# Start-up order of the weight splits, and the first group's three-way key split moved to the vector engine

A Trainium2 kernel in raw Bass, reviewed for correctness before it was run.

## The reference

~~~python
import numpy as np
import jax
import jax.numpy as jnp
def _softmax(x, axis=-1):
    return jax.nn.softmax(x, axis=axis)
def _gelu(x):
    return jax.nn.gelu(x, approximate=True)
def _silu(x):
    return jax.nn.silu(x)
def _sigmoid(x):
    return jax.nn.sigmoid(x)
def _layernorm(x, axis=-1, eps=1e-05):
    m = jnp.mean(x, axis=axis, keepdims=True)
    v = jnp.var(x, axis=axis, keepdims=True)
    return (x - m) / jnp.sqrt(v + eps)
def _scatter_add(tgt, idx, src, axis=0):
    return tgt.at[idx].add(src)
def _segment_sum(src, seg, n):
    return jax.ops.segment_sum(src, seg, n)
kernel_name = 'mk_xattn_ffn_d1_seqx_r4_735e3a'
def setup_inputs(seed: int=0):
    np.random.seed(seed)
    _w = jnp.asarray
    def _rec_inputs():
        import jax
        import jax.numpy as jnp
        _rk = jax.random.key(seed)
        x = 0.0002417 + 0.9998 * jax.random.normal(jax.random.fold_in(_rk, 1), (64, 128, 256), jnp.float32)
        _lenS = 128 - jax.random.randint(jax.random.fold_in(_rk, 7), (64,), 0, max(1, 128 // 4) + 1, jnp.int32)
        _lenS2 = 128 - jax.random.randint(jax.random.fold_in(_rk, 8), (64,), 0, max(1, 128 // 4) + 1, jnp.int32)
        _ctx_1024P = jax.random.normal(jax.random.fold_in(_rk, 11), (64, 16, 256), jnp.float32)
        _ctx_1024c = jax.random.dirichlet(jax.random.fold_in(_rk, 511), 0.3 * jnp.ones((16,), jnp.float32), (64, 128))
        _ctx_1024t = jnp.einsum('bsk,bkd->bsd', _ctx_1024c, _ctx_1024P)
        _ctx_1024t = _ctx_1024t * jax.lax.rsqrt(jnp.mean(jnp.square(_ctx_1024t)) + 1e-12) * 0.953939
        ctx_1024 = 7.22013e-05 + 1.00017 * (_ctx_1024t + 0.3 * jax.random.normal(jax.random.fold_in(_rk, 611), (64, 128, 256), jnp.float32))
        _validS = jnp.arange(128)[None, :] < _lenS[:, None]
        _validS2 = jnp.arange(128)[None, :] < _lenS2[:, None]
        _causal = jnp.tril(jnp.ones((128, 128), dtype=bool))
        mask_Bx1x1xS2_if1 = jnp.where(jnp.ones((64, 1, 1, 128), dtype=bool), 1, 0).astype(jnp.int32)
        return (x, ctx_1024, mask_Bx1x1xS2_if1)
    x, ctx_1024, mask_Bx1x1xS2_if1 = _rec_inputs()
    def _L0_xattn_setup():
        import jax, jax.numpy as jnp
        import numpy as np
        EMBED = 256
        HEADS = 16
        HEAD_DIM = EMBED // HEADS
        key = jax.random.key(seed)
        ks = jax.random.split(key, 12)
        N, L, E = (4, 512, EMBED)
        s = 1.0 / np.sqrt(E)
        return {'values': jax.random.normal(ks[0], (N, L, E), jnp.float32), 'keys': jax.random.normal(ks[1], (N, L, E), jnp.float32), 'query': jax.random.normal(ks[2], (N, L, E), jnp.float32), 'mask': jnp.ones((N, 1, 1, L), jnp.int32), 'Wv': jax.random.normal(ks[3], (E, E), jnp.float32) * s, 'bv': jnp.zeros((E,), jnp.float32), 'Wk': jax.random.normal(ks[4], (E, E), jnp.float32) * s, 'bk': jnp.zeros((E,), jnp.float32), 'Wq': jax.random.normal(ks[5], (E, E), jnp.float32) * s, 'bq': jnp.zeros((E,), jnp.float32), 'Wo': jax.random.normal(ks[6], (E, E), jnp.float32) * s, 'bo': jnp.zeros((E,), jnp.float32)}
    _L0_xattn_all = _L0_xattn_setup()
    _L0_xattn_in = {k: v for k, v in _L0_xattn_all.items() if k in ('Wv', 'bv', 'Wk', 'bk', 'Wq', 'bq', 'Wo', 'bo')}
    del _L0_xattn_all
    def _L0_ffn_setup():
        import jax, jax.numpy as jnp
        import numpy as np
        HIDDEN = 256
        INTER = 1024
        key = jax.random.key(seed)
        k1, k2, k3, k4, k5 = jax.random.split(key, 5)
        hidden_states = jax.random.normal(k1, (4, 512, HIDDEN), dtype=jnp.float32)
        W1 = jax.random.normal(k2, (HIDDEN, INTER), dtype=jnp.float32) * (1.0 / np.sqrt(HIDDEN))
        b1 = jax.random.normal(k3, (INTER,), dtype=jnp.float32) * 0.02
        W2 = jax.random.normal(k4, (INTER, HIDDEN), dtype=jnp.float32) * (1.0 / np.sqrt(INTER))
        b2 = jax.random.normal(k5, (HIDDEN,), dtype=jnp.float32) * 0.02
        return {'hidden_states': hidden_states, 'W1': W1, 'b1': b1, 'W2': W2, 'b2': b2}
    _L0_ffn_all = _L0_ffn_setup()
    _L0_ffn_in = {k: v for k, v in _L0_ffn_all.items() if k in ('W1', 'b1', 'W2', 'b2')}
    del _L0_ffn_all
    return {'x': x, 'ctx_1024': ctx_1024, 'mask_Bx1x1xS2_if1': mask_Bx1x1xS2_if1, 'L0_xattn_Wv': _L0_xattn_in['Wv'], 'L0_xattn_bv': _L0_xattn_in['bv'], 'L0_xattn_Wk': _L0_xattn_in['Wk'], 'L0_xattn_bk': _L0_xattn_in['bk'], 'L0_xattn_Wq': _L0_xattn_in['Wq'], 'L0_xattn_bq': _L0_xattn_in['bq'], 'L0_xattn_Wo': _L0_xattn_in['Wo'], 'L0_xattn_bo': _L0_xattn_in['bo'], 'L0_ffn_W1': _L0_ffn_in['W1'], 'L0_ffn_b1': _L0_ffn_in['b1'], 'L0_ffn_W2': _L0_ffn_in['W2'], 'L0_ffn_b2': _L0_ffn_in['b2']}
def reference(x, ctx_1024, mask_Bx1x1xS2_if1, L0_xattn_Wv, L0_xattn_bv, L0_xattn_Wk, L0_xattn_bk, L0_xattn_Wq, L0_xattn_bq, L0_xattn_Wo, L0_xattn_bo, L0_ffn_W1, L0_ffn_b1, L0_ffn_W2, L0_ffn_b2):
    import jax
    import jax.numpy as jnp
    def _L0_xattn_ref(values, keys, query, mask, Wv, bv, Wk, bk, Wq, bq, Wo, bo):
        import jax, jax.numpy as jnp
        import numpy as np
        EMBED = 256
        HEADS = 16
        HEAD_DIM = EMBED // HEADS
        N, L, E = values.shape
        H, D = (HEADS, HEAD_DIM)
        v = (values @ Wv + bv).reshape(N, L, H, D)
        k = (keys @ Wk + bk).reshape(N, L, H, D)
        q = (query @ Wq + bq).reshape(N, L, H, D)
        energy = jnp.einsum('nqhd,nkhd->nhqk', q, k)
        energy = jnp.where(mask == 0, jnp.float32(-1e+20), energy)
        attn = jax.nn.softmax(energy / np.sqrt(D), axis=3)
        out = jnp.einsum('nhqk,nkhd->nqhd', attn, v).reshape(N, L, E)
        return out @ Wo + bo
    def _L0_ffn_ref(hidden_states, W1, b1, W2, b2):
        import jax, jax.numpy as jnp
        import numpy as np
        HIDDEN = 256
        INTER = 1024
        h = jax.nn.relu(jnp.einsum('bsh,hi->bsi', hidden_states, W1) + b1)
        return jnp.einsum('bsi,ih->bsh', h, W2) + b2
    x = x + _L0_xattn_ref(ctx_1024, ctx_1024, _layernorm(x, axis=-1), mask_Bx1x1xS2_if1, L0_xattn_Wv, L0_xattn_bv, L0_xattn_Wk, L0_xattn_bk, L0_xattn_Wq, L0_xattn_bq, L0_xattn_Wo, L0_xattn_bo)
    x = x + _L0_ffn_ref(_layernorm(x, axis=-1), L0_ffn_W1, L0_ffn_b1, L0_ffn_W2, L0_ffn_b2)
    return x
_drawn_inputs = setup_inputs
def setup_inputs(seed=0):
    import zlib
    import numpy as np
    out = dict(_drawn_inputs(seed))
    spreads = {'L0_xattn_bv': (0.0, 0.1),
     'L0_xattn_bk': (0.0, 0.8),
     'L0_xattn_bq': (0.0, 0.377),
     'L0_xattn_bo': (0.0, 0.1)}
    factors = {'L0_ffn_b1': 5.457, 'L0_ffn_b2': 3.912}
    for name, (base, spread) in spreads.items():
        noise = np.random.default_rng([zlib.crc32(name.encode()), seed]).standard_normal(out[name].shape)
        drawn = base * np.exp(spread * noise) if base else spread * noise
        out[name] = jnp.asarray(drawn.astype(out[name].dtype))
    for name, factor in factors.items():
        out[name] = (out[name] * factor).astype(out[name].dtype)
    return out
~~~

## The kernel before

This version passed the check below.

Parts that the change does not touch are left out, as marked.

~~~python
import numpy as np
import concourse.bass as bass
from concourse import mybir
from contextlib import ExitStack
B, S, E, HEADS, F = 64, 128, 256, 16, 1024
D = E // HEADS
P = 128
GB = 2
T = GB * S
GROUPS = B // GB
KT = E // P
FT = F // P
HH = P // D
QUADS = HEADS // 4
EPS = 1e-5
MASKED = float(np.float32(-1e20))
SCORE_SCALE = 1.0 / float(np.sqrt(D))
PAIRS = ((0, 0), (0, 1), (1, 0), (0, 2), (1, 1), (2, 0))
ROWS_PRODUCTS = len(PAIRS) * D
ROWS_MASK = ROWS_PRODUCTS + 3
ROWS_MAX = ROWS_MASK + 3
PAIR_OF_ONES = float(np.array([0x3F803F80], np.uint32).view(np.float32)[0])
def stage_lags():
    return {"N": 0, "A": 1, "B": 2, "C": 3, "G": 4, "F": 5}
LAG = stage_lags()
class Step:
    def __init__(self, pair, k, in_loop):
        self.pair, self.k, self.in_loop = pair, k, in_loop
    def has(self, stage):
        return self.in_loop or 0 <= self.k - LAG[stage] < GROUPS
    def before(self):
        return Step(self.pair, self.k - 1, self.in_loop)
    def parity(self, stage):
        return (self.k - LAG[stage]) % 2
    def group(self, stage):
        return self.pair * 2 + (self.k - LAG[stage])
    def count(self, stage, per, done):
        return self.pair * (2 * per) + (per * (self.k - LAG[stage]) + done)
    def count_alternate(self, stage, per, done):
        return self.pair * per + (per * ((self.k - LAG[stage]) // 2) + done)
def split3(value):
    parts, rest = [], np.float32(value)
# ... lines 43 to 49 left out
def build(nc, x, ctx_t, mask, wq, wk, wv, wo, w1, w2, bq, bk, bv, bo, b1, b2, out):
    fp32, f32r, bf16, i32 = mybir.dt.float32, mybir.dt.float32r, mybir.dt.bfloat16, mybir.dt.int32
    ALU, ACT, AX = mybir.AluOpType, mybir.ActivationFunctionType, mybir.AxisListType
# ... lines 53 to 56 left out
    with ctx:
        def sb(name, shape, dt=fp32):
            return ctx.enter_context(nc.sbuf_tensor(name, shape, dt))
        def sem(name):
            return ctx.enter_context(nc.semaphore(name))
        w_cols = {"wq": KT * E, "wk": KT * E, "wv": KT * E, "wo": KT * E, "w1": KT * F, "w2": FT * E}
        w_at = {n: sum(list(w_cols.values())[:i]) for i, n in enumerate(w_cols)}
        w_raw = sb("w_raw", [P, sum(w_cols.values())])
# ... lines 65 to 80 left out
        xnT_hi, xnT_lo = sb("xnT_hi", [P, KT, T], f32r), sb("xnT_lo", [P, KT, T], f32r)
        q_rest, k_rest = sb("q_rest", [P, KT, T]), sb("k_rest", [P, KT, T])
        q_parts, k_parts = sb("q_parts", [P, 3, KT, T], bf16), sb("k_parts", [P, 3, KT, T], bf16)
        q_rows = [sb(f"q_rows{i}", [P, HEADS, T], bf16) for i in range(2)]
        k_rows = [sb(f"k_rows{i}", [P, HEADS, T], bf16) for i in range(2)]
# ... lines 86 to 101 left out
        scores = [ctx.enter_context(nc.psum_tensor(f"scores{i}", [P, HEADS // 2, S], fp32)) for i in range(2)]
        attn_ps = ctx.enter_context(nc.psum_tensor("attn_ps", [P, QUADS, S], fp32))
        bank = {n: ctx.enter_context(nc.psum_tensor(f"bank_{n}", [P, 2, T], fp32)) for n in "ABC"}
# ... lines 105 to 116 left out
        q_mm, k_mm, v_mm = sem("q_mm"), sem("k_mm"), sem("v_mm")
        q_out, k_out, q_hi_done, k_hi_done = sem("q_out"), sem("k_out"), sem("q_hi_done"), sem("k_hi_done")
        q_split, k_split, v_done = sem("q_split"), sem("k_split"), sem("v_done")
        q_rows_in, k_rows_in = [sem("q_rows_in0"), sem("q_rows_in1")], [sem("k_rows_in0"), sem("k_rows_in1")]
        scores_mm, max_done, max_split, maxT_mm, max_rows_done = sem("scores_mm"), sem("max_done"), sem("max_split"), sem("maxT_mm"), sem("max_rows_done")
# ... lines 122 to 137 left out
        FILLS = [("xnT", "A", "C", xnT_lo_done, 1), ("q", "A", "B", q_out, 1), ("x2T", "G", "A", x2T_lo_done, 1),
# ... lines 139 to 141 left out
        BANK_OF = {name: bank[b] for name, _, b, _, _ in FILLS}
        def bank_free(eng, st, name):
            names = [f[0] for f in FILLS]
            me = FILLS[names.index(name)]
            here = [(st, f) for f in FILLS[:names.index(name)] if f[2] == me[2] and st.has(f[1])]
            prev, back = st, []
            while not here and not back:
                prev = prev.before()
                if not prev.in_loop and prev.k < 0:
                    return
                back = [(prev, f) for f in FILLS if f[2] == me[2] and prev.has(f[1])]
            at, f = (here or back)[-1]
            done = 1 if f[4] == 1 else int(f[0][1:]) + 1
            eng.wait_ge(f[3], at.count(f[1], f[4], done))
        def over_steps(eng, run_step):
            first = LAG["F"] + (GROUPS - LAG["F"]) % 2
            for k in range(first):
                run_step(Step(0, k, False))
            with eng.Fori(0, (GROUPS - first) // 2) as pair:
                run_step(Step(pair, first, True))
                run_step(Step(pair, first + 1, True))
            for k in range(GROUPS, GROUPS + LAG["F"]):
                run_step(Step(0, k, False))
        block = ctx.enter_context(nc.Block())
        @block.sync
        def _(sp):
            def load_weights(*names):
                for n in names:
                    w = {"wq": wq, "wk": wk, "wv": wv, "wo": wo, "w1": w1, "w2": w2}[n]
                    sp.dma_start(w_raw[:, w_at[n]:w_at[n] + w_cols[n]], w).then_inc(w_loaded[n], 16)
            def load_group(st):
                group, par = st.group("N"), st.parity("N")
                if st.in_loop or st.k > 1:
                    alone(sp, sp_passed, xn_done, st.count("A", GB, 0))
                    alone(sp, sp_passed, ctx_lo_done, st.count("A", 1, 0))
                    alone(sp, sp_passed, keep_done, st.count("A", 1, 0))
                    alone(sp, sp_passed, mask_parts_done, st.count("A", 1, 0))
                sp.dma_start(x_in[par][:, :, :], x_g[group]).then_inc(x_loaded[par], 16)
                if not st.in_loop and st.k == 0:
                    load_weights("wq", "wk")
                sp.dma_start(ctx_in[par][:, :, :], ctx_t[group]).then_inc(ctx_loaded[par], 16)
                sp.dma_start(mask_in[par][:, :], mask_g[group].to_broadcast((P, T))).then_inc(mask_loaded[par], 16)
            load_group(Step(0, 0, False))
            for t, v in ((bq_col, bq), (bk_col, bk), (b1_col, b1)):
                sp.dma_start(t[:, :], v).then_inc(consts_loaded, 16)
            for t, v in ((bv_row, bv), (bo_row, bo), (b2_row, b2)):
                sp.dma_start(t[:, 0, :], v.to_broadcast((P, E))).then_inc(consts_loaded, 16)
            load_weights("wv", "wo")
            def run_step(st):
                if st.has("N") and (st.in_loop or st.k > 0):
                    load_group(st)
                if not st.in_loop and st.k == 1:
                    load_weights("w1", "w2")
                if st.has("C"):
                    alone(sp, sp_passed, x2_done, st.count("C", 1, 0))
                    sp.dma_start(x_res[:, :, :], x_g[st.group("C")]).then_inc(res_loaded, 16)
                    alone(sp, sp_passed, attn_out, st.count("C", GB, GB))
                    alone(sp, sp_passed, attn_split, st.count("C", 2, 0))
                    for half, dst in ((0, numer), (1, denom)):
                        sp.dma_start(dst[:, :, :], attn_raw[half::2, :, :]).then_inc(packed, 16)
                if st.has("F"):
                    alone(sp, sp_passed, y_done, st.count("F", 1, 1))
                    sp.dma_start(out_g[st.group("F")], x2_bias[st.parity("F")][:, :, :]).then_inc(out_stored[st.parity("F")], 16)
                if st.has("A"):
                    par = st.parity("A")
                    if st.in_loop or st.k > LAG["A"] + 1:
                        alone(sp, sp_passed, shifted_mm, st.count("B", 2 * GB, 0))
                    alone(sp, sp_passed, mask_parts_done, st.count("A", 1, 1))
                    if st.k == LAG["A"]:
                        sp.wait_ge(k_rows_set, 2)
                        sp.wait_ge(q_rows_set, 2)
                    sp.dma_start(k_rows[par][ROWS_PRODUCTS:ROWS_MASK, :, :],
                                 mask_parts[:, :].unsqueeze(1).to_broadcast((3, HEADS, T))).then_inc(k_rows_in[par], 16)
                    for which, rows, parts, rows_in, hi_done, split in (
                            (0, q_rows, q_parts, q_rows_in, q_hi_done, q_split), (1, k_rows, k_parts, k_rows_in, k_hi_done, k_split)):
                        for part in range(3):
                            if part == 0:
# ... lines 219 to 228 left out
        def _(pool):
# ... lines 230 to 235 left out
            nc.gpsimd.memset(minus_half[:, :], -0.5).then_inc(consts_set, 1)
            pool.wait_ge(consts_set, 3)
            def set_ones():
                for i in range(2):
                    nc.gpsimd.memset(v_ones[i][:, :, :, :, :], 1.0).then_inc(v_ones_set, 1)
                    pool.wait_ge(v_ones_set, i + 1)
                for i in range(2):
                    nc.gpsimd.memset(k_rows[i][ROWS_PRODUCTS:P, :, :].bitcast(fp32), PAIR_OF_ONES).then_inc(k_rows_set, 1)
                    pool.wait_ge(k_rows_set, i + 1)
            def split_in_three(st, hi_done, done, parts, rest):
                alone(pool, pool_passed, hi_done, st.count("A", 1, 1))
                nc.gpsimd.tensor_tensor(rest[:, :, :], rest[:, :, :], parts[:, 0, :, :], ALU.subtract).then_inc(done, 1)
                alone(pool, pool_passed, done, st.count("A", 3, 1))
                nc.gpsimd.tensor_scalar(parts[:, 1, :, :], rest[:, :, :], 1.0, 1.0, ALU.mult, ALU.mult).then_inc(done, 1)
                alone(pool, pool_passed, done, st.count("A", 3, 2))
                nc.gpsimd.tensor_tensor(parts[:, 2, :, :], rest[:, :, :], parts[:, 1, :, :], ALU.subtract).then_inc(done, 1)
            def run_step(st):
                if st.has("C"):
                    alone(pool, pool_passed, res_loaded, st.count("C", 16, 16))
                    if st.k == LAG["C"]:
                        pool.wait_ge(consts_loaded, 6 * 16)
                    nc.gpsimd.tensor_tensor(x_res[:, :, :], x_res[:, :, :], bo_row[:, :, :].to_broadcast((P, GB, E)),
                                            ALU.add).then_inc(res_bias, 1)
                if st.has("A"):
                    split_in_three(st, q_hi_done, q_split, q_parts, q_rest)
                    split_in_three(st, k_hi_done, k_split, k_parts, k_rest)
                if st.has("C"):
                    alone(pool, pool_passed, recip_done, st.count("C", 2, 2))
                    nc.gpsimd.tensor_tensor(numer[:, :, :], numer[:, :, :], denom[:, :, :], ALU.mult).then_inc(attn_norm, 1)
                    alone(pool, pool_passed, attn_norm, st.count("C", 1, 1))
                    alone(pool, pool_passed, o_mm, st.count("C", 1, 0))
                    nc.gpsimd.tensor_scalar(attn_hi[:, :, :], numer[:, :, :], 1.0, 1.0, ALU.mult,
                                            ALU.mult).then_inc(attn_split, 1)
                    alone(pool, pool_passed, attn_split, st.count("C", 2, 1))
                    nc.gpsimd.tensor_tensor(attn_lo[:, :, :], numer[:, :, :], attn_hi[:, :, :].bitcast(fp32),
                                            ALU.subtract).then_inc(attn_split, 1)
                if st.has("N"):
                    alone(pool, pool_passed, n_var_done, st.count("N", 1, 1))
                    nc.gpsimd.tensor_tensor(n_rstd[:, :], n_var[:, :], minus_half[:, :], ALU.pow).then_inc(n_pow, 1)
                    par = st.parity("N")
                    alone(pool, pool_passed, ctx_loaded[par], st.count_alternate("N", 16, 16))
                    alone(pool, pool_passed, v_mm, st.count("N", 1, 0))
                    nc.gpsimd.tensor_scalar(ctx_hi[:, :, :], ctx_in[par][:, :, :], 1.0, 1.0, ALU.mult,
                                            ALU.mult).then_inc(ctx_hi_done, 1)
                    alone(pool, pool_passed, ctx_hi_done, st.count("N", 1, 1))
                    nc.gpsimd.tensor_tensor(ctx_lo[:, :, :], ctx_in[par][:, :, :], ctx_hi[:, :, :].bitcast(fp32),
                                            ALU.subtract).then_inc(ctx_lo_done, 1)
                if not st.in_loop and st.k == 0:
                    set_ones()
                if st.has("C"):
                    alone(pool, pool_passed, c_var_done, st.count("C", 1, 1))
                    nc.gpsimd.tensor_tensor(c_rstd[:, :], c_var[:, :], minus_half[:, :], ALU.pow).then_inc(c_pow, 1)
                    if st.has("F"):
                        alone(pool, pool_passed, out_stored[st.parity("F")], st.count_alternate("F", 16, 16))
                    nc.gpsimd.tensor_tensor(x2_bias[st.parity("C")][:, :, :], x2[:, :, :],
                                            b2_row[:, :, :].to_broadcast((P, GB, E)), ALU.add).then_inc(x2_bias_done, 1)
            over_steps(pool, run_step)
        @block.scalar
        def _(act):
            def weights_hi(*names):
                for n in names:
                    act.wait_ge(w_loaded[n], 16)
                    nc.scalar.activation(w_hi[n][:, :], w_raw[:, w_at[n]:w_at[n] + w_cols[n]], ACT.Copy).then_inc(w_split_hi, 1)
            weights_hi("wq", "wk")
            def run_step(st):
                def transposed_hi(stage, name, mm, hi, done, used, used_count):
                    alone(act, act_passed, mm, st.count(stage, 1, 1))
                    alone(act, act_passed, used, used_count)
                    nc.scalar.activation(hi[:, :, :], BANK_OF[name][:, :, :], ACT.Copy).then_inc(done, 1)
                def max_rows_out(j):
                    alone(act, act_passed, maxT_mm, st.count("B", GB, j + 1))
                    alone(act, act_passed, max_rows_in, st.count("B", 16 * GB, 16 * j))
                    nc.scalar.activation(max_rows[:, :], max_ps, ACT.Copy).then_inc(max_rows_done, 1)
# ... lines 309 to 333 left out
                    alone(act, act_passed, f_mm, st.count("G", 1, 0))
                    nc.scalar.activation(hid_hi[:, 2 * i:2 * i + 2, :], hid[i % 3][:, :, :], ACT.Copy).then_inc(hid_hi_done, 1)
                def queries_out():
                    if st.k == LAG["A"]:
                        act.wait_ge(consts_loaded, 6 * 16)
                    alone(act, act_passed, q_mm, st.count("A", 1, 1))
                    alone(act, act_passed, q_split, st.count("A", 3, 0))
                    for t in range(KT):
                        ins = nc.scalar.activation(q_rest[:, t, :], BANK_OF["q"][:, t, :], ACT.Identity, bias=bq_col[:, t:t + 1])
                    ins.then_inc(q_out, 1)
                def queries_top():
                    alone(act, act_passed, q_out, st.count("A", 1, 1))
                    top_part(q_rest, q_parts, q_rows_in, 96, q_hi_done)
                def top_part(rest, parts, rows_in, per, done):
                    if st.in_loop or st.k > LAG["A"]:
                        last = st.before()
                        alone(act, act_passed, rows_in[last.parity("A")], last.count_alternate("A", per, per))
                    nc.scalar.activation(parts[:, 0, :, :], rest[:, :, :], ACT.Copy).then_inc(done, 1)
                if st.has("C"):
                    attn_evac("C", 1)
                if st.has("A"):
                    transposed_hi("A", "xnT", xnT_mm, xnT_hi, xnT_hi_done, q_mm, st.count("A", 1, 0))
                if st.has("B"):
                    max_rows_out(0)
                    max_rows_move(0)
                if not st.in_loop and st.k == LAG["A"]:
                    weights_hi("wv", "wo", "w1", "w2")
                if st.has("A"):
                    queries_out()
                if st.has("G"):
                    transposed_hi("G", "x2T", x2T_mm, x2T_hi, x2T_hi_done, hid_mm, st.count("G", 4, 0))
                if st.has("A"):
                    queries_top()
                if st.has("B"):
                    exps(0, 0)
                if st.has("A"):
                    alone(act, act_passed, k_out, st.count("A", 1, 1))
                    top_part(k_rest, k_parts, k_rows_in, 112, k_hi_done)
                if st.has("B"):
                    exps(0, 1)
                if st.has("G"):
                    hidden(0)
                    hidden_hi(0)
                    hidden(1)
                    hidden_hi(1)
                if st.has("B"):
                    attn_evac("B", 0)
                if st.has("G"):
                    hidden(2)
                    hidden_hi(2)
                if st.has("B"):
                    max_rows_out(1)
                if st.has("G"):
                    hidden(3)
                if st.has("B"):
                    max_rows_move(1)
                if st.has("G"):
                    hidden_hi(3)
                if st.has("B"):
                    exps(1, 0)
                    exps(1, 1)
            over_steps(act, run_step)
        @block.vector
        def _(dve):
            for n, r in enumerate((2, 1, 0)):
                if n:
                    dve.wait_ge(masked_set, n)
                nc.vector.memset(masked_part[0:r + 1, :], split3(MASKED)[r]).then_inc(masked_set, 1)
            dve.wait_ge(masked_set, 3)
            for i in range(2):
                nc.vector.memset(q_rows[i][ROWS_PRODUCTS:P, :, :].bitcast(fp32), PAIR_OF_ONES).then_inc(q_rows_set, 1)
            def weights_lo(*names):
                for n in names:
                    raw = w_raw[:, w_at[n]:w_at[n] + w_cols[n]]
                    dve.wait_ge(w_split_hi, list(w_cols).index(n) + 1)
                    nc.vector.tensor_tensor(w_lo[n][:, :], raw, w_hi[n][:, :].bitcast(fp32), ALU.subtract).then_inc(w_split, 1)
            def run_step(st):
                def statistics(stage, src, stats, mv, var, bn, ag, var_done):
                    for j in range(GB):
                        nc.vector.bn_stats(stats[:, j, :], src[:, j, :]).then_inc(bn, 1)
                    for j in range(GB):
                        alone(dve, dve_passed, bn, st.count(stage, GB, GB))
                        nc.vector.bn_aggr(mv[:, j, :], stats[:, j, :]).then_inc(ag, 1)
                    dve.wait_ge(ag, st.count(stage, GB, GB))
                    nc.vector.tensor_scalar_add(var[:, :], mv[:, :, 1], EPS).then_inc(var_done, 1)
                def normalise(stage, src, mv, rstd, pow_done, dst, done):
                    alone(dve, dve_passed, pow_done, st.count(stage, 1, 1))
                    for j in range(GB):
                        nc.vector.tensor_scalar(dst[:, j, :], src[:, j, :], mv[:, j, 0:1], rstd[:, j:j + 1],
                                                ALU.subtract, ALU.mult).then_inc(done, 1)
                def maxima(j):
                    for half in range(2):
                        alone(dve, dve_passed, scores_mm, st.count("B", 2 * GB, 2 * j + half + 1))
                        nc.vector.tensor_reduce(minus_max[:, half * 8:half * 8 + 8], scores[half][:, :, :], axis=AX.X,
                                                op=ALU.max, negate=True).then_inc(max_done, 1)
                    alone(dve, dve_passed, max_done, st.count("B", 2 * GB, 2 * j + 2))
                    alone(dve, dve_passed, maxT_mm, st.count("B", GB, j))
                    nc.vector.tensor_copy(max_parts[:, 0, :], minus_max[:, :]).then_inc(max_split, 1)
                    dve.wait_ge(max_split, st.count("B", 4 * GB, 4 * j + 1))
                    nc.vector.tensor_tensor(max_rest[:, :], minus_max[:, :], max_parts[:, 0, :], ALU.subtract).then_inc(max_split, 1)
                    dve.wait_ge(max_split, st.count("B", 4 * GB, 4 * j + 2))
                    nc.vector.tensor_copy(max_parts[:, 1, :], max_rest[:, :]).then_inc(max_split, 1)
                    dve.wait_ge(max_split, st.count("B", 4 * GB, 4 * j + 3))
                    nc.vector.tensor_tensor(max_parts[:, 2, :], max_rest[:, :], max_parts[:, 1, :], ALU.subtract).then_inc(max_split, 1)
                def transposed_lo(stage, name, hi, lo, hi_done, done):
                    alone(dve, dve_passed, hi_done, st.count(stage, 1, 1))
                    nc.vector.tensor_tensor(lo[:, :, :], BANK_OF[name][:, :, :], hi[:, :, :].bitcast(fp32),
                                            ALU.subtract).then_inc(done, 1)
                def hidden_lo(i):
                    alone(dve, dve_passed, hid_hi_done, st.count("G", 4, i + 1))
                    nc.vector.tensor_tensor(hid_lo[:, 2 * i:2 * i + 2, :], hid[i % 3][:, :, :],
                                            hid_hi[:, 2 * i:2 * i + 2, :].bitcast(fp32), ALU.subtract).then_inc(hid_lo_done, 1)
                def mask_out():
                    par = st.parity("A")
                    alone(dve, dve_passed, mask_loaded[par], st.count_alternate("A", 16, 16))
                    nc.vector.tensor_scalar(keep[:, :], mask_in[par][:, :], 0.0, None, ALU.not_equal).then_inc(keep_done, 1)
                    if st.in_loop or st.k > LAG["A"]:
                        last = st.before()
                        alone(dve, dve_passed, k_rows_in[last.parity("A")], last.count_alternate("A", 112, 112))
                    nc.vector.tensor_scalar(mask_parts[:, :], mask_in[par][0:3, :], 0.0, masked_part[:, 0:1],
                                            ALU.is_equal, ALU.mult).then_inc(mask_parts_done, 1)
                def keys_out():
                    alone(dve, dve_passed, k_mm, st.count("A", 1, 1))
                    alone(dve, dve_passed, keep_done, st.count("A", 1, 1))
                    alone(dve, dve_passed, k_split, st.count("A", 3, 0))
                    if st.k == LAG["A"]:
                        dve.wait_ge(consts_loaded, 6 * 16)
                    for t in range(KT):
                        ins = nc.vector.scalar_tensor_tensor(out=k_rest[:, t, :], in0=BANK_OF["k"][:, t, :],
                                                             scalar=bk_col[:, t:t + 1], in1=keep[:, :],
                                                             op0=ALU.add, op1=ALU.mult)
                    ins.then_inc(k_out, 1)
                def reciprocals(tile):
                    alone(dve, dve_passed, packed, st.count("C", 32, 32))
                    nc.vector.reciprocal(denom[:, tile, :], denom[:, tile, :]).then_inc(recip_done, 1)
                def values_out():
                    if st.k == LAG["A"]:
                        dve.wait_ge(v_ones_set, 2)
                    alone(dve, dve_passed, v_mm, st.count("A", 1, 1))
                    for j in range(GB):
                        ins = nc.vector.tensor_tensor(
                            v_ones[st.parity("A")][:, j, :, :, 0], BANK_OF["v"][:, j, :].rearrange("p (h d) -> p h d", d=D),
                            bv_row[:, 0, :].rearrange("p (h d) -> p h d", d=D), ALU.add)
                    ins.then_inc(v_done, 1)
                if st.has("B"):
                    maxima(0)
                if st.has("A"):
                    transposed_lo("A", "xnT", xnT_hi, xnT_lo, xnT_hi_done, xnT_lo_done)
                if st.has("G"):
                    alone(dve, dve_passed, x2T_mm, st.count("G", 1, 0))
                    normalise("G", x2, c_mv, c_rstd, c_pow, x2n, x2n_done)
                if st.has("F"):
                    alone(dve, dve_passed, f_mm, st.count("F", 1, 1))
                    alone(dve, dve_passed, x2_bias_done, st.count("F", 1, 1))
                    y = x2_bias[st.parity("F")]
                    nc.vector.tensor_tensor(y[:, :, :], BANK_OF["f"][:, :, :], y[:, :, :], ALU.add).then_inc(y_done, 1)
                if st.has("A"):
                    mask_out()
                if st.has("C"):
                    reciprocals(0)
                if st.has("G"):
                    transposed_lo("G", "x2T", x2T_hi, x2T_lo, x2T_hi_done, x2T_lo_done)
                if not st.in_loop and st.k == 1:
                    weights_lo("wv")
                if not st.in_loop and st.k == 2:
                    weights_lo("w2")
                if st.has("A"):
                    keys_out()
                if not st.in_loop and st.k == 1:
                    weights_lo("wo", "w1")
                if st.has("C"):
                    reciprocals(1)
                if st.has("N"):
                    par = st.parity("N")
                    alone(dve, dve_passed, x_loaded[par], st.count_alternate("N", 16, 16))
                    statistics("N", x_in[par], n_stats, n_mv, n_var, n_bn, n_ag, n_var_done)
                if st.has("B"):
                    maxima(1)
                if st.has("G"):
                    hidden_lo(0)
                    hidden_lo(1)
                    hidden_lo(2)
                if st.has("N"):
                    alone(dve, dve_passed, xnT_mm, st.count("N", 1, 0))
                    normalise("N", x_in[st.parity("N")], n_mv, n_rstd, n_pow, xn, xn_done)
                if st.has("G"):
                    hidden_lo(3)
                if st.has("A"):
                    values_out()
                if st.has("C"):
                    alone(dve, dve_passed, o_mm, st.count("C", 1, 1))
                    alone(dve, dve_passed, res_bias, st.count("C", 1, 1))
                    alone(dve, dve_passed, x2_bias_done, st.count("C", 1, 0))
                    nc.vector.tensor_tensor(x2[:, :, :], BANK_OF["o"][:, :, :], x_res[:, :, :], ALU.add).then_inc(x2_done, 1)
                    alone(dve, dve_passed, x2_done, st.count("C", 1, 1))
                    statistics("C", x2, c_stats, c_mv, c_var, c_bn, c_ag, c_var_done)
                if not st.in_loop and st.k == 0:
                    weights_lo("wq", "wk")
            over_steps(dve, run_step)
        @block.tensor
        def _(pe):
            w = {n: (w_hi[n][:, :].rearrange("p (k m) -> p k m", k=KT if n != "w2" else FT),
                     w_lo[n][:, :].rearrange("p (k m) -> p k m", k=KT if n != "w2" else FT)) for n in w_cols}
            def three_passes(out_ap, lhs, rhs, steps, first=True, last=True):
                runs = [(a, b, k) for k in steps for a, b in ((1, 0), (0, 1), (0, 0))]
                for n, (a, b, k) in enumerate(runs):
                    ins = nc.tensor.matmul(out_ap, lhs(a, k), rhs(b, k), start=first and n == 0,
                                           stop=last and n == len(runs) - 1)
                return ins
            def run_step(st):
                def score_rows(j, rows, done, slot_free):
                    par = st.parity("B")
                    for half in range(2):
                        slot_free(half)
                        for i in range(8):
                            h = half * 8 + i
                            ks = k_rows[par][0:rows, h, j * S:(j + 1) * S]
                            qs = q_rows[par][0:rows, h, j * S:(j + 1) * S]
                            a, b = (qs, ks) if rows == ROWS_MASK else (ks, qs)
                            ins = nc.tensor.matmul(scores[half][:, i, :], a, b, start=True, stop=True)
                        ins.then_inc(done, 1)
                def plain_scores(j):
                    if j == 0:
                        par = st.parity("B")
                        pe.wait_ge(q_rows_in[par], st.count_alternate("B", 96, 96))
                        pe.wait_ge(k_rows_in[par], st.count_alternate("B", 112, 112))
                    def slot_free(half):
                        if st.in_loop or st.k > LAG["B"] or j > 0:
                            pe.wait_ge(probs_done, st.count("B", 2 * GB, 2 * j - 1 + half))
                    score_rows(j, ROWS_MASK, scores_mm, slot_free)
# ... lines 564 to 606 left out
                def second_product(stage, j, half):
# ... lines 608 to 612 left out
                    ins = three_passes(BANK_OF["f"][:, j, :], lambda a, k: (hid_hi, hid_lo)[a][:, k, j * S:(j + 1) * S],
                                       lambda b, k: w["w2"][b][:, k, :], steps, half == 0, half == 1)
                    if j == GB - 1 and half == 1:
                        ins.then_inc(f_mm, 1)
                def first_product(i):
# ... lines 618 to 620 left out
                    for u in range(2):
                        f = 2 * i + u
                        ins = three_passes(BANK_OF[f"h{i}"][:, u, :], lambda a, k: w["w1"][a][:, k, f * P:(f + 1) * P],
                                           lambda b, k: (x2T_hi, x2T_lo)[b][:, k, :], range(KT))
                    ins.then_inc(hid_mm, 1)
# ... lines 626 to 630 left out
                if a:
                    if st.k == LAG["A"]:
                        pe.wait_ge(consts_set, 3)
                    transposes("A", "xnT", xn, xn_done, xnT_mm)
# ... lines 635 to 639 left out
                if a:
                    pe.wait_ge(xnT_lo_done, st.count("A", 1, 1))
                    if st.k == LAG["A"]:
                        pe.wait_ge(w_split, 1)
                    project("q", "wq", xnT_hi, xnT_lo, q_mm)
                if g:
                    transposes("G", "x2T", x2n, x2n_done, x2T_mm)
                if a:
                    pe.wait_ge(ctx_lo_done, st.count("A", 1, 1))
                    if st.k == LAG["A"]:
                        pe.wait_ge(w_split, 2)
                    project("k", "wk", ctx_hi, ctx_lo, k_mm)
                if b:
                    shifted_scores(0)
                if g:
                    if st.k == LAG["G"]:
                        pe.wait_ge(w_split, 6)
                    first_product(0)
# ... lines 658 to 666 left out
                if a:
                    if st.k == LAG["A"]:
                        pe.wait_ge(w_split, 3)
                    rows_out("v", (ctx_hi, ctx_lo), "wv", v_mm)
                if g:
                    second_product("G", 0, 0)
                if c:
                    if st.k == LAG["C"]:
                        pe.wait_ge(w_split, 4)
                    pe.wait_ge(attn_split, st.count("C", 2, 2))
                    rows_out("o", (attn_hi, attn_lo), "wo", o_mm)
                if b:
                    shifted_scores(1)
# ... lines 680 to 682 left out
_INS = ["x", "ctx_t", "mask", "wq", "wk", "wv", "wo", "w1", "w2", "bq", "bk", "bv", "bo", "b1", "b2"]
def kernel(**inputs):
# ... lines 685 to 689 left out
    def by_dim(w):
        return w.reshape(w.shape[0], HH, KT, D).transpose(0, 2, 3, 1).reshape(w.shape[0], E)
    wo = n["Wo"].reshape(2, KT, 4, D, E).transpose(1, 2, 3, 0, 4).reshape(E, E)
    arrays = {
        "x": n["x"],
        "ctx_t": n["ctx_1024"].reshape(GROUPS, GB, S, KT, P).transpose(0, 4, 3, 1, 2).reshape(GROUPS, P, KT, T),
        "mask": n["mask_Bx1x1xS2_if1"],
        "wq": tiles(by_dim(n["Wq"])), "wk": tiles(by_dim(n["Wk"])), "wv": tiles(n["Wv"]), "wo": tiles(wo),
        "w1": tiles(n["W1"]), "w2": tiles(n["W2"]),
        "bq": by_dim(n["bq"][None]).reshape(KT, P).T, "bk": by_dim(n["bk"][None]).reshape(KT, P).T,
        "bv": n["bv"][None], "bo": n["bo"][None], "b1": n["b1"].reshape(FT, P).T, "b2": n["b2"][None],
# ... lines 701 to 703 left out
    args = [nc.dram_tensor(f"in_{k}", arrays[k].shape, mybir.dt.from_np(arrays[k].dtype), kind="ExternalInput").ap()
            for k in _INS]
    out = nc.dram_tensor("out", (B, S, E), mybir.dt.float32, kind="ExternalOutput").ap()
# ... lines 707 to 710 left out
~~~

## The change

The change shortens the pipeline's first trips. ACT and DVE split only `wv` and `wo` ahead of the first keys, and leave `w1` and `w2` for later in step 1, since the FFN does not need them until step 4. The first group's keys are split into three bf16 parts on DVE instead of Pool, so Pool is free to go on after the queries. One-time guards drop `not st.in_loop`, because the loop's step numbers never take those values.

~~~diff
--- before.py
+++ after.py
@@ -176,9 +176,9 @@
                     alone(sp, sp_passed, ctx_lo_done, st.count("A", 1, 0))
                     alone(sp, sp_passed, keep_done, st.count("A", 1, 0))
                     alone(sp, sp_passed, mask_parts_done, st.count("A", 1, 0))
                 sp.dma_start(x_in[par][:, :, :], x_g[group]).then_inc(x_loaded[par], 16)
-                if not st.in_loop and st.k == 0:
+                if st.k == 0:
                     load_weights("wq", "wk")
                 sp.dma_start(ctx_in[par][:, :, :], ctx_t[group]).then_inc(ctx_loaded[par], 16)
                 sp.dma_start(mask_in[par][:, :], mask_g[group].to_broadcast((P, T))).then_inc(mask_loaded[par], 16)
             load_group(Step(0, 0, False))
@@ -189,9 +189,9 @@
             load_weights("wv", "wo")
             def run_step(st):
                 if st.has("N") and (st.in_loop or st.k > 0):
                     load_group(st)
-                if not st.in_loop and st.k == 1:
+                if st.k == 1:
                     load_weights("w1", "w2")
                 if st.has("C"):
                     alone(sp, sp_passed, x2_done, st.count("C", 1, 0))
                     sp.dma_start(x_res[:, :, :], x_g[st.group("C")]).then_inc(res_loaded, 16)
@@ -257,9 +257,10 @@
                     nc.gpsimd.tensor_tensor(x_res[:, :, :], x_res[:, :, :], bo_row[:, :, :].to_broadcast((P, GB, E)),
                                             ALU.add).then_inc(res_bias, 1)
                 if st.has("A"):
                     split_in_three(st, q_hi_done, q_split, q_parts, q_rest)
-                    split_in_three(st, k_hi_done, k_split, k_parts, k_rest)
+                    if st.k > LAG["A"]:
+                        split_in_three(st, k_hi_done, k_split, k_parts, k_rest)
                 if st.has("C"):
                     alone(pool, pool_passed, recip_done, st.count("C", 2, 2))
                     nc.gpsimd.tensor_tensor(numer[:, :, :], numer[:, :, :], denom[:, :, :], ALU.mult).then_inc(attn_norm, 1)
                     alone(pool, pool_passed, attn_norm, st.count("C", 1, 1))
@@ -279,9 +280,9 @@
                                             ALU.mult).then_inc(ctx_hi_done, 1)
                     alone(pool, pool_passed, ctx_hi_done, st.count("N", 1, 1))
                     nc.gpsimd.tensor_tensor(ctx_lo[:, :, :], ctx_in[par][:, :, :], ctx_hi[:, :, :].bitcast(fp32),
                                             ALU.subtract).then_inc(ctx_lo_done, 1)
-                if not st.in_loop and st.k == 0:
+                if st.k == 0:
                     set_ones()
                 if st.has("C"):
                     alone(pool, pool_passed, c_var_done, st.count("C", 1, 1))
                     nc.gpsimd.tensor_tensor(c_rstd[:, :], c_var[:, :], minus_half[:, :], ALU.pow).then_inc(c_pow, 1)
@@ -355,10 +356,10 @@
                     transposed_hi("A", "xnT", xnT_mm, xnT_hi, xnT_hi_done, q_mm, st.count("A", 1, 0))
                 if st.has("B"):
                     max_rows_out(0)
                     max_rows_move(0)
-                if not st.in_loop and st.k == LAG["A"]:
-                    weights_hi("wv", "wo", "w1", "w2")
+                if st.k == LAG["A"]:
+                    weights_hi("wv", "wo")
                 if st.has("A"):
                     queries_out()
                 if st.has("G"):
                     transposed_hi("G", "x2T", x2T_mm, x2T_hi, x2T_hi_done, hid_mm, st.count("G", 4, 0))
@@ -368,8 +369,10 @@
                     exps(0, 0)
                 if st.has("A"):
                     alone(act, act_passed, k_out, st.count("A", 1, 1))
                     top_part(k_rest, k_parts, k_rows_in, 112, k_hi_done)
+                if st.k == LAG["A"]:
+                    weights_hi("w1", "w2")
                 if st.has("B"):
                     exps(0, 1)
                 if st.has("G"):
                     hidden(0)
@@ -462,8 +465,15 @@
                         ins = nc.vector.scalar_tensor_tensor(out=k_rest[:, t, :], in0=BANK_OF["k"][:, t, :],
                                                              scalar=bk_col[:, t:t + 1], in1=keep[:, :],
                                                              op0=ALU.add, op1=ALU.mult)
                     ins.then_inc(k_out, 1)
+                def first_keys_split():
+                    dve.wait_ge(k_hi_done, 1)
+                    nc.vector.tensor_tensor(k_rest[:, :, :], k_rest[:, :, :], k_parts[:, 0, :, :], ALU.subtract).then_inc(k_split, 1)
+                    dve.wait_ge(k_split, 1)
+                    nc.vector.tensor_copy(k_parts[:, 1, :, :], k_rest[:, :, :]).then_inc(k_split, 1)
+                    dve.wait_ge(k_split, 2)
+                    nc.vector.tensor_tensor(k_parts[:, 2, :, :], k_rest[:, :, :], k_parts[:, 1, :, :], ALU.subtract).then_inc(k_split, 1)
                 def reciprocals(tile):
                     alone(dve, dve_passed, packed, st.count("C", 32, 32))
                     nc.vector.reciprocal(denom[:, tile, :], denom[:, tile, :]).then_inc(recip_done, 1)
                 def values_out():
@@ -492,16 +502,14 @@
                 if st.has("C"):
                     reciprocals(0)
                 if st.has("G"):
                     transposed_lo("G", "x2T", x2T_hi, x2T_lo, x2T_hi_done, x2T_lo_done)
-                if not st.in_loop and st.k == 1:
-                    weights_lo("wv")
-                if not st.in_loop and st.k == 2:
-                    weights_lo("w2")
+                if st.k == LAG["A"]:
+                    weights_lo("wv", "wo")
                 if st.has("A"):
                     keys_out()
-                if not st.in_loop and st.k == 1:
-                    weights_lo("wo", "w1")
+                if st.k == LAG["A"]:
+                    first_keys_split()
                 if st.has("C"):
                     reciprocals(1)
                 if st.has("N"):
                     par = st.parity("N")
@@ -526,10 +534,12 @@
                     alone(dve, dve_passed, x2_bias_done, st.count("C", 1, 0))
                     nc.vector.tensor_tensor(x2[:, :, :], BANK_OF["o"][:, :, :], x_res[:, :, :], ALU.add).then_inc(x2_done, 1)
                     alone(dve, dve_passed, x2_done, st.count("C", 1, 1))
                     statistics("C", x2, c_stats, c_mv, c_var, c_bn, c_ag, c_var_done)
-                if not st.in_loop and st.k == 0:
+                if st.k == 0:
                     weights_lo("wq", "wk")
+                if st.k == LAG["A"]:
+                    weights_lo("w1", "w2")
             over_steps(dve, run_step)
         @block.tensor
         def _(pe):
             w = {n: (w_hi[n][:, :].rearrange("p (k m) -> p k m", k=KT if n != "w2" else FT),
~~~

## The check

The check is the build for the chip, then a run in the instruction-level simulator with its race detector on. The run must end, and the outputs must be finite and agree with the reference within bounds. The ways it can end:

A. it passes
B. a data race: two accesses to the same memory (SBUF, PSUM or DRAM) that nothing orders, a PSUM bank conflict among them
C. a semaphore race: a wait that different increments can meet, or an increment or clear that is not ordered with a wait and can change what the wait sees
D. deadlock or hang: instructions wait on each other for ever, whether the build finds the cycle, the simulator stops, or the run times out
E. NaN or inf turns up in an output or on the way
F. wrong values: finite, but they differ from the reference by more than the check allows
G. a read of memory that was never written or still holds another tile's data, or an access out of bounds
H. the build refuses the kernel: no space, an operand or instruction that the hardware rules do not allow, or a check of the builder such as low-precision accumulation
I. the chip stops the program with an error

## The review, before the run

**Guards without `not st.in_loop`.** `first = LAG["F"] + (GROUPS - LAG["F"]) % 2` is 5 + 27 % 2 = 6. The prologue runs k = 0..5, the loop body carries k = 6 and 7, and the tail runs 32..36. The tests `st.k == 0`, `st.k == 1` and `st.k == LAG["A"]` (1) each match one prologue step only. `st.k > LAG["A"]` is true for every later A step, including both loop bodies and k = 32. Exactly one group changes engine.

**`k_split` counts.** DVE gives increments 1, 2 and 3 in step 1, in Pool's old order: rest, part 1, part 2. SP therefore sees the same meaning for each count.
- In step 2, `keys_out` waits for `st.count("A", 3, 0)` = 3.
- Pool's first increment brings the count to 4, and its own wait is `count("A", 3, 1)` = 3·1 + 1 = 4.

**Two engines on one semaphore.** This place deserves the least trust. Pool's fourth increment must follow DVE's third. Pool waits for `k_hi_done` ≥ 2, which ACT gives after `k_out` ≥ 2. DVE gives that after its step-2 wait for `k_split` ≥ 3. The chain is closed, so the two engines' increments never overlap. SP's step-1 waits also precede increment 4, because ACT's `top_part` waits for the 112 of the last `k_rows_in`.

**`k_rest` and `k_parts` in step 1.**
- DVE writes `k_rest`, ACT reads it after `k_out`, and DVE overwrites it only after `dve.wait_ge(k_hi_done, 1)`. The write after ACT's read is ordered.
- The Trainium skill's page "VectorE: DVE Perf Modes" says the drain alone does not protect a same-engine read after write. Here `dve.wait_ge(k_split, 1)` and `dve.wait_ge(k_split, 2)` separate the three instructions.
- Pool's later overwrite of `k_parts[1]` and `k_parts[2]` follows `k_hi_done` 2, hence the earlier DMAs out of them.

**Deadlock in step 1.**
- DVE now waits for `w_split_hi` ≥ 4 before `keys_out`. ACT reaches `weights_hi("wv", "wo")` right after `transposed_hi`, and SP issued both loads in its preamble.
- DVE then waits for `k_hi_done`. ACT needs `q_mm` and `k_out`, and DVE has already supplied `xnT_lo_done`, `w_split` 2 and `k_out`. There is no cycle.
- `weights_hi("w1", "w2")` needs loads that SP issues in step 1 before its A-stage waits. `load_group` takes no waits at k = 1.
- DVE's closing `weights_lo("w1", "w2")` needs `w_split_hi` 6, which ACT gives without waiting on later DVE work.
- Pool no longer waits for `k_hi_done` 1. Its q split and N work keep their explicit waits, among them `q_hi_done` for the split and `n_var_done`, `ctx_loaded`, `v_mm` for the N work.

**Weight counters.** The order stays wq, wk, wv, wo, w1, w2 on both ACT and DVE. `list(w_cols).index(n) + 1` therefore still names the right hi part. PE's waits for 1, 2, 3, 4 and 6 keep their meaning. Count 6 now arrives at the end of DVE's step 1, ahead of its use in step 4.

**Edges lost with Pool's step-1 key split.** `ctx_hi` and `ctx_lo` reuse is held by `v_mm`, `n_rstd` by `n_var_done`, and the `k_rows` and `v_ones` memsets by `k_rows_set` and `v_ones_set`. None relied on the removed work.

**Build and numerics.** Subtract of fp32 and bf16, and `tensor_copy` from fp32 to bf16, already appear on DVE in `maxima`. The in-place operand is an exact overlap. `tensor_copy` rounds to bf16 as Pool's multiply by 1.0 did. All operands start at partition 0, and the new split touches no PSUM.

**Left open.** The bodies of `alone` and of SP's part loop are not shown. The new code uses plain `wait_ge`, as `maxima` does, and preserves every count the part loop could wait for.

Chances: A 90%, B 3%, C 3%, D 2%, E 0.3%, F 0.7%, G 0.3%, H 0.5%, I 0.2%.

Forecast: A

## The result

The version passed the check.

## Which parts matter

Each of these was run through the same check:

- the change without its part at lines 180 to 180 (from `if not st.in_loop and st.k == 0:`) of the kernel before: passed the check
- the change without its part at lines 193 to 261 (from `if not st.in_loop and st.k == 1:`) of the kernel before: failed with a data race ("RaceCondition: Single-core race (core 0) / READ(k_rest) without proper synchronization with prior op WRITE(k_rest) which is DVE instruction #22, but this READ is only synchronized with DVE instructions through #21. / Prior Instruction I-1589 : DVE TensorTensor wait:S[k_hi_done]>=1 out=[dt.float32@k_rest_set:[[512, 128], [1, 512]]] in=[dt.float32@k_rest_set:[[512, 128], [1, 512]], dt.bfloat16@k_parts_set:[[1536, 128], [1, 512]]] op=AluOpType.subtract  update:S[k_split]++1")

## Why

**What the runs show.** The full change passed. The run that kept `if not st.in_loop and st.k == 0:` at line 180 also passed. With `first` = 5 + 27 % 2 = 6, the loop body carries k = 6 and 7 and the tail k = 32 to 36, so the old and new guards choose the same steps.

The run without the part at lines 193 to 261 failed with a data race on `k_rest`. That part holds SP's guard for `w1` and `w2`, which by the same arithmetic changes nothing, and Pool's new `if st.k > LAG["A"]:`. Without the second, Pool splits the first keys while DVE's `first_keys_split` does the same.

The message names the prior write: a DVE subtract with `wait:S[k_hi_done]>=1` and `S[k_split]++1`, which is the first instruction of `first_keys_split`. The printed text does not name the reader. Pool's first subtract fits. It waits only for `k_hi_done` ≥ 1, and that orders it after ACT, hence after `keys_out`, but not after DVE's next instruction. The guard on Pool is what keeps this race out.

**`k_split` over two engines.** In step 1 DVE raises it to 1, 2 and 3, in Pool's old order. Pool's first increment, in step 2, makes it 4, and Pool's own wait is `st.count("A", 3, 1)` = 3·1 + 1 = 4.

The order is closed by a chain. DVE's `keys_out` in step 2 waits for `st.count("A", 3, 0)` = 3 before it raises `k_out` to 2. ACT waits for that before it raises `k_hi_done` to 2. Pool starts its split on that 2. Had Pool kept its split, step 1 would have added six increments where every later count expects three. The run reported the data race first, so the effect of those counts is not run.

**`k_rest` and `k_parts`.** ACT reads `k_rest` for the top part, and DVE overwrites it in place only after `dve.wait_ge(k_hi_done, 1)`. Inside the split, `dve.wait_ge(k_split, 1)` and `dve.wait_ge(k_split, 2)` order each DVE read after the DVE write it needs. A version without them is not run.

In step 2 ACT overwrites `k_parts[:, 0]` only after `k_out` = 2, which follows all of DVE's split, and after 112 on `k_rows_in[0]`, so the row DMAs have landed. Pool's writes to the other two parts follow ACT's `k_hi_done` = 2.

**Weight splits.** ACT issues wq, wk, wv, wo, w1, w2 in that order, and DVE waits for `list(w_cols).index(n) + 1` in the same order. PE's waits for 3, 4 and 6 on `w_split` therefore keep their meaning. Another order on ACT would let DVE subtract a part not yet written (not run).

**Progress in step 1.** In code order, ACT runs `transposed_hi`, `weights_hi("wv", "wo")`, `queries_out`, `queries_top`, the keys' `top_part`, then `weights_hi("w1", "w2")`. DVE runs, among other steps, `transposed_lo`, `weights_lo("wv", "wo")`, `keys_out`, `first_keys_split`, and last `weights_lo("w1", "w2")`. In these steps ACT waits directly on DVE for `k_out`, and DVE on ACT for `xnT_hi_done`, `w_split_hi` and `k_hi_done`; these waits close no cycle. Both also wait on PE and on loads. SP issues the `w1` and `w2` loads in step 1 ahead of its A-stage waits.

**Not settled.** The moved weight splits and the move of the key split were not run separately, and nothing shows whether start-up became faster. The bodies of `alone` and of SP's part loop are left out.

## On a chip

The code shows an explicit wait at each printed hand-over of the moved key split, and the Trainium skill's page "VectorE: DVE Perf Modes" says the pipeline drain alone would not protect a same-engine read after write on silicon. Nothing shown compares the bf16 rounding of DVE's `tensor_copy` with that of Pool's multiply by 1.0 on a chip. The skill's SBUF page adds that DVE instructions with two SBUF inputs can block Pool's reads, which affects time and not values.

## The review in hindsight

The forecast was right. The step that decided it was to count `k_split` across the change of engine: DVE gives 1 to 3, Pool starts at 4, and the chain from `keys_out` through ACT's `k_hi_done` = 2 keeps the two apart.

The review called this the place of least trust, and the run without lines 193 to 261 failed in the same key split, in step 1. The race reported there was on the buffer `k_rest`, not on the semaphore. The review's sentence "Exactly one group changes engine" is the condition that run broke. It reached it by evaluating both guards over all steps.

Its reading of the dropped `not st.in_loop` is borne out for line 180 by a run. One thin spot: "None relied on the removed work" is supported by a short list of waits rather than by a walk through every Pool instruction after the removed split. The pass bears it out.

## What to carry to other kernels

When one trip's work moves to another engine, check that the guard on the new engine and the guard left on the old one between them select each trip exactly once. The run that kept both copies failed with a race on the shared buffer, because a wait that covered the original producer did not cover the second engine's in-place write. Then count the shared semaphore across the hand-over, and find the chain that puts the new engine's last increment before the old engine's next one. For consecutive steps on one VectorE, keep a semaphore wait between dependent instructions, since the skill says the drain does not make the read safe.
